# A change to a kernel

A Trainium2 kernel in raw Bass. Each change is traced through the code before it is run; then its result is given, and at the end why.

## The inputs

The reference program's inputs, by name, type and shape:

~~~text
x: float32 [8, 128, 256]
ctx_2048: float32 [8, 128, 256]
mask_Bx1x2048_fk1: float32 [8, 1, 256]
L0_attn_Wq: float32 [256, 2048]
L0_attn_Wk: float32 [256, 2048]
L0_attn_Wv: float32 [256, 4096]
L0_attn_Wo: float32 [4096, 256]
L0_attn_Wa: float32 [256, 16]
L0_attn_Wb: float32 [256, 16]
L0_attn_qcw: float32 [2048, 4]
L0_attn_qcb: float32 [2048]
L0_attn_kcw: float32 [2048, 4]
L0_attn_kcb: float32 [2048]
L0_attn_vcw: float32 [4096, 4]
L0_attn_vcb: float32 [4096]
L0_xattn_Wq: float32 [128, 128]
L0_xattn_bq: float32 [128]
L0_xattn_Wk: float32 [128, 128]
L0_xattn_bk: float32 [128]
L0_xattn_Wv: float32 [128, 128]
L0_xattn_bv: float32 [128]
L0_ffn_router_w: float32 [8, 256]
L0_ffn_shared_gate: float32 [176, 256]
L0_ffn_shared_up: float32 [176, 256]
L0_ffn_shared_down: float32 [256, 176]
L0_ffn_w_gate: float32 [8, 176, 256]
L0_ffn_w_up: float32 [8, 176, 256]
L0_ffn_w_down: float32 [8, 256, 176]
~~~

## The kernel

This version passes the check below. Parts that the changes do not touch are left out, as marked.

~~~python
from contextlib import ExitStack
import numpy as np
import concourse.bass as bass
from concourse import mybir
F32, F16, BF16 = mybir.dt.float32, mybir.dt.float16, mybir.dt.bfloat16
ACT = mybir.ActivationFunctionType
ALU = mybir.AluOpType
AX = mybir.AxisListType
P = 128
B, T, H = 8, 128, 256
CH = H // P
HK, DK, VE = 16, 128, 256
TAPS = 4
TILES = 2 + VE // P
G = 2
NB = B // G
TOK = NB * T
STEPS = HK * G
LOOPS = STEPS // 4 - 2
LEVELS = 7
XH, XD = 16, 8
NE, NI, NIH = 8, 176, 88
WT = NE * NI // P
CSCALE = 1024.0
WSCALE = 64.0
NEG = -1e30
EPS = 1e-5
XBIG = 1e6 * XD ** 0.5 / WSCALE
UNITS = B * 8
LAG = 6
US = NB * T + T // 2
# ... lines 32 to 54 left out
    spread = np.zeros((2 * NE, WT * P), np.float32)
# ... lines 56 to 61 left out
    def __init__(self, i, c):
        self.i, self.c = i, c
    def at(self, d):
        return Step(self.i, self.c + d)
    def valid(self):
        return self.i is not None or 0 <= self.c < STEPS
    def count(self, per, upto):
        return per * self.c + upto if self.i is None else self.i * (4 * per) + (per * self.c + upto)
    @property
    def head(self):
        return self.c // 2 if self.i is None else self.i * 2 + self.c // 2
    @property
    def group(self):
        return self.c % 2
def need(eng, sem, value):
    if isinstance(value, int) and value <= 0:
        return
    eng.wait_ge(sem, value)
# ... lines 80 to 87 left out
def build(nc, d, out):
    with ExitStack() as whole:
        def sem(name):
            return whole.enter_context(nc.semaphore(name))
        def sb(name, shape, dt, ctx=whole):
            return ctx.enter_context(nc.sbuf_tensor(name, shape, dt))
        psum = whole.enter_context(nc.psum_tensor("psum", [P, 8, 512], F32))
        bank = [psum[:, n, :] for n in range(4)]
        quad = psum[:, 4:8, :]
        x1 = sb("x1", [P, B, H], F32)
        xn = sb("xn", [P, B, H], F32)
        ident = sb("ident", [P, P], F32)
        ident16 = sb("ident16", [P, P], F16)
# ... lines 101 to 155 left out
        rows = lb("rows", [P, P], BF16)
# ... lines 157 to 185 left out
        def fb(name, shape, dt):
            return sb(name, shape, dt, late)
        wgb = fb("wgb", [P, CH, WT, P], BF16)
        wub = fb("wub", [P, CH, WT, P], BF16)
        wdb = fb("wdb", [P, WT, H], BF16)
        spread = fb("spread", [2 * NE, WT, P], F16)
# ... lines 192 to 205 left out
        ft = fb("ft", [P, CH, B * T], F32)
        ftb = fb("ftb", [P, CH, B * T], BF16)
        sgt = fb("sgt", [P, CH, NI], F32)
        sut = fb("sut", [P, CH, NI], F32)
        sdt = fb("sdt", [NIH, 2, H], F32)
        rwt = fb("rwt", [P, CH, NE], F32)
        iota8 = fb("iota8", [P, NE], F32)
        logit = fb("logit", [P, B, NE], F32)
        expl = fb("expl", [P, B, NE], F32)
        nmax = fb("nmax", [P, B], F32)
        esum = fb("esum", [P, B], F32)
        ersum = fb("ersum", [P, B], F32)
        top = fb("top", [P, B, 8], F32)
        topi = fb("topi", [P, B, 8], mybir.dt.uint32)
        topf = fb("topf", [P, B, 8], F32)
        hot = fb("hot", [P, 2, B, NE], F32)
        comb = fb("comb", [P, B, NE], F32)
        combs = fb("combs", [P, B, 2, NE], F16)
        combt = fb("combt", [2 * NE, B * T], F16)
        sig = fb("sig", [P, 2, TOK], F32)
        hu = fb("hu", [P, 2, TOK], F32)
        he = fb("he", [P, 3, TOK], BF16)
        sigf = fb("sigf", [NIH, 2, TOK], F32)
        hs = fb("hs", [NIH, G, 2, TOK], F32)
# ... lines 230 to 233 left out
        x_loaded, consts_loaded, xattn_loaded, experts_loaded, ffn_loaded, stored = [sem(n) for n in names]
        consts_cast, eps_set, tables_loaded = sem("consts_cast"), sem("eps_set"), sem("tables_loaded")
        stats_done, aggr_done, lnvar_done, rstd_done, xn_done = [sem(n) for n in ("stats_done", "aggr_done", "lnvar_done", "rstd_done", "xn_done")]
# ... lines 237 to 254 left out
        xdone, result = sem("xdone"), sem("result")
# ... lines 256 to 258 left out
                   "e_psum", "e_done", "o_psum", "den_ln", "den_exp", "den_masked", "av_sb", "av_moved", "o_scaled", "late_set", "v_wide")
        (x_masked, q_psum, q_high, q_stack, max_psum, max_done, max_scaled, max_split, row_psum, q_full,
         e_psum, e_done, o_psum, den_ln, den_exp, den_masked, av_sb, av_moved, o_scaled, late_set, v_wide) = [sem(n) for n in x_names]
        f_names = ("ft_psum", "ft_sb", "ftb_sb", "lg_psum", "lg_sb", "lg_max", "lg_exp", "route", "comb_split", "comb_psum", "comb_rows", "sh_psum",
                   "sh_sig", "sh_h", "gu_psum", "gate_sig", "gated", "cb_psum", "he_done", "down_done", "f_psum", "acc_step")
        (ft_psum, ft_sb, ftb_sb, lg_psum, lg_sb, lg_max, lg_exp, route, comb_split, comb_psum, comb_rows, sh_psum,
         sh_sig, sh_h, gu_psum, gate_sig, gated, cb_psum, he_done, down_done, f_psum, acc_step) = [sem(n) for n in f_names]
        ubank = [bank[0], bank[1]]
        ebank = [bank[2], bank[3]]
        bt, bx, ctk, cx = [quad[:, n, :] for n in range(4)]
        rowsp = ebank[0].bitcast(BF16)[:, 0:P]
        normp = ebank[1][:, 0:2 * NB]
        pairs = [psum[:, 2 * n:2 * n + 2, :] for n in range(3)]
# ... lines 272 to 277 left out
                order.append(("exp", n - LAG))
        place = {unit: n for n, unit in enumerate(order)}
        def pair_of(kind, n):
            return pairs[place[kind, n] % 3]
        def freed(kind, n):
            before = place[kind, n] - 3
            return order[before] if before >= 0 else None
        block = whole.enter_context(nc.Block())
        @block.sync
        def _(sp):
            for b in range(B):
                sp.dma_start(x1[:, b, :], x_in[:, b, :]).then_inc(x_loaded, 16)
            sp.dma_start(ident[:], d["ident"]).then_inc(consts_loaded, 16)
            sp.dma_start(tri[:], d["tri"]).then_inc(consts_loaded, 16)
            sp.dma_start(levels[:], d["levels"]).then_inc(consts_loaded, 16)
            sp.dma_start(wab[:, :, 0:HK], d["L0_attn_Wa"].rearrange("(c p) n -> p c n", p=P)).then_inc(consts_loaded, 16)
            sp.dma_start(wab[:, :, HK:], d["L0_attn_Wb"].rearrange("(c p) n -> p c n", p=P)).then_inc(consts_loaded, 16)
            sp.dma_start(cw[:], d["conv_w"]).then_inc(consts_loaded, 16)
            sp.dma_start(cb[:], d["conv_b"]).then_inc(consts_loaded, 16)
            def load_w(h):
                hs_ = bass.ds(h * DK, DK)
                sp.dma_start(wraw[:, 0], d["L0_attn_Wk"].rearrange("(c p) n -> p c n", p=P)[:, :, hs_]).then_inc(w_loaded, 16)
                sp.dma_start(wraw[:, 1], d["L0_attn_Wq"].rearrange("(c p) n -> p c n", p=P)[:, :, hs_]).then_inc(w_loaded, 16)
                for v in range(2):
                    sp.dma_start(wraw[:, 2 + v], d["L0_attn_Wv"].rearrange("(c p) n -> p c n", p=P)[:, :, bass.ds(h * VE + v * P, P)]).then_inc(w_loaded, 16)
            def load_wo(h, ring):
                sp.dma_start(wo[:, ring], d["L0_attn_Wo"].rearrange("(v p) n -> p v n", p=P)[:, bass.ds(h * 2, 2), :]).then_inc(wo_loaded[ring], 16)
            def slot(k):
                a = k.at(2)
                if k.i is None and k.c == 1:
                    sp.wait_ge(gate_psum, 1)
                    sp.wait_ge(xt_low, B)
                    sp.dma_start(ctxs, d["ctx_2048"].rearrange("b p s -> p b s")).then_inc(ctx_loaded, 16)
                if k.c % 2 == 0:
                    if k.i is None and k.c == -2:
                        load_w(0)
                        load_wo(0, 0)
                    nxt = k.at(4)
                    if nxt.valid():
                        need(sp, w_split, nxt.head)
                        load_w(nxt.head)
                        if nxt.c // 2 >= 2:
                            sp.wait_ge(z_psum, nxt.at(-4).count(2, 4))
                        load_wo(nxt.head, (nxt.c // 2) % 2)
            slots(sp, slot)
            def move_rows(b):
                sp.wait_ge(av_sb, b + 1)
                need(sp, o_scaled, b - 1)
                for kind in (1, 0):
                    for p in range(0, P, 2 * XD):
                        r, cb = p // 32, p // 16 % 2
                        sp.dma_start(moved[p:p + 16, b % 2, kind], avs[32 * r + 16 * kind:32 * r + 16 * kind + 16, b % 2, cb * H:(cb + 1) * H]).then_inc(av_moved, 16)
            sp.wait_ge(late_set, 2)
            for b in range(B):
                move_rows(b)
            sp.wait_ge(xdone, B)
            for dst, name in ((sgt, "shared_gate_t"), (sut, "shared_up_t"), (rwt, "router_t")):
                sp.dma_start(dst[:], d[name].rearrange("(c p) n -> p c n", p=P)).then_inc(ffn_loaded, 16)
            sp.dma_start(sdt[:], d["shared_down_t"].rearrange("(c p) n -> p c n", p=NIH)).then_inc(ffn_loaded, 16)
            sp.dma_start(iota8[:], d["iota8"]).then_inc(ffn_loaded, 16)
            sp.dma_start(spread[:], d["spread"]).then_inc(ffn_loaded, 16)
            for b in range(B):
                sp.wait_ge(result, b // 2 + 1)
                sp.dma_start(out_v[:, b, :], x1[:, b, :]).then_inc(stored, 16)
            sp.wait_ge(stored, 16 * B)
        @block.gpsimd
        def _(pool):
# ... lines 345 to 353 left out
            pool.wait_ge(consts_loaded, 16 * 7)
            g.tensor_copy(ident16[:], ident[:]).then_inc(consts_cast, 1)
            g.tensor_copy(identb[:], ident[:]).then_inc(consts_cast, 1)
            g.tensor_scalar(ident64[:], ident[:], 64.0, None, ALU.mult).then_inc(consts_cast, 1)
            g.tensor_scalar(cw[:], cw[:], 1.0 / WSCALE, None, ALU.mult).then_inc(conv_scaled, 1)
            for dst, src in ((maskrow[:], d["mask_row"].partition_broadcast(P)),
# ... lines 360 to 491 left out
            def weigh(b):
                pool.wait_ge(den_exp, b + 1)
                need(pool, o_scaled, b - 1)
                g.tensor_tensor(rmask[:, b % 2], rden[:, b % 2], maskrow[:, b], ALU.mult).then_inc(den_masked, 1)
                pool.wait_ge(den_masked, b + 1)
                need(pool, xdone, b - 1)
                g.tensor_tensor(oadd[:, b % 2], moved[:, b % 2, 0], rmask[:, b % 2], ALU.mult).then_inc(o_scaled, 1)
# ... lines 499 to 526 left out
            for b in range(B):
                pool.wait_ge(xn_done, 2 * B + b + 1)
                g.tensor_tensor(x1[:, b], x1[:, b], xn[:, b], ALU.add).then_inc(acc_step, 1)
        def norm_act(act, n, bs):
            act.wait_ge(aggr_done, (0, B, B, 2 * B)[n] + bs.stop)
            if n == 0:
                act.wait_ge(eps_set, 1)
            nc.scalar.activation(lnv[:, bs], mv[:, bs, 1], ACT.Ln, bias=epsc[:, 0:1]).then_inc(lnvar_done, 1)
            act.wait_ge(lnvar_done, n + 1)
            nc.scalar.activation(rstd[:, bs], lnv[:, bs], ACT.Exp, scale=-0.5).then_inc(rstd_done, 1)
        @block.scalar
        def _(act):
            s = nc.scalar
            norm_act(act, 0, slice(0, B))
            for b in range(B):
                act.wait_ge(xt_psum, b + 1)
                s.activation(xt[:, :, b * T:(b + 1) * T], bank[b % 2][:, 0:H].rearrange("p (c t) -> p c t", c=CH), ACT.Copy).then_inc(xt_full, 1)
                act.wait_ge(xt_full, b + 1)
                s.activation(xth[:, :, b * T:(b + 1) * T], xt[:, :, b * T:(b + 1) * T], ACT.Copy).then_inc(xt_high, 1)
            act.wait_ge(gate_step, 1)
            s.activation(ga[:], gz[:], ACT.Abs).then_inc(gate_act, 1)
            act.wait_ge(gate_act, 1)
            s.activation(ga[:], ga[:], ACT.Exp, scale=-1.0).then_inc(gate_act, 1)
            act.wait_ge(gate_act, 2)
            s.activation(ga[:], ga[:], ACT.Ln, bias=1.0).then_inc(gate_act, 1)
# ... lines 552 to 666 left out
            def q_split(h):
                act.wait_ge(q_psum, h + 1)
                need(act, q_stack, h - 1)
                s.activation(qh[:, h % 2], misc, ACT.Copy).then_inc(q_high, 1)
            def weights(n):
# ... lines 672 to 674 left out
                s.activation(et[:, gq % 4, 2 * rp:2 * rp + 2].rearrange("p r a t -> p (r a t)"), pair_of("exp", n).rearrange("p r n -> p (r n)"),
                             ACT.Exp, scale=XD ** -0.5).then_inc(e_done, 1)
            def gather(b):
                act.wait_ge(o_psum, 4 * b + 4)
                need(act, av_moved, 256 * (b - 1))
                s.activation(avs[:, b % 2], avb, ACT.Copy).then_inc(av_sb, 1)
            def inverse(b):
                act.wait_ge(av_moved, 256 * (b + 1))
                need(act, den_exp, b)
                s.activation(lden[:], moved[:, b % 2, 1], ACT.Ln).then_inc(den_ln, 1)
                act.wait_ge(den_ln, b + 1)
                need(act, den_masked, b - 1)
                s.activation(rden[:, b % 2], lden[:], ACT.Exp, scale=-1.0).then_inc(den_exp, 1)
            q_split(0)
            q_split(1)
            for n in range(UNITS + LAG):
                if n >= LAG:
# ... lines 692 to 696 left out
                    inverse(m // 8)
                if n >= 4 and n % 4 == 0 and n // 4 + 1 < 2 * B:
                    q_split(n // 4 + 1)
            gather(B - 1)
            inverse(B - 1)
            norm_act(act, 3, slice(0, B))
            for b in range(B):
                act.wait_ge(ft_psum, b + 1)
                cols = slice(b * T, (b + 1) * T)
                s.activation(ft[:, :, cols], bank[b % 2][:, 0:H].rearrange("p (c t) -> p c t", c=CH), ACT.Copy).then_inc(ft_sb, 1)
                act.wait_ge(ft_sb, b + 1)
                s.activation(ftb[:, :, cols], ft[:, :, cols], ACT.Copy).then_inc(ftb_sb, 1)
            act.wait_ge(lg_max, 2)
            s.activation(expl[:], logit[:], ACT.Exp).then_inc(lg_exp, 1)
            for n in range(2 * G):
                act.wait_ge(sh_psum, n + 1)
                need(act, sh_h, n - 1)
                s.activation(sigf[:, n % 2], psum[0:NIH, 4 + n % 2, :], ACT.Sigmoid).then_inc(sh_sig, 1)
            act.wait_ge(comb_psum, 1)
            s.activation(combt[:], bank[2].bitcast(F16)[0:2 * NE, :], ACT.Copy).then_inc(comb_rows, 1)
            for n in range(G * WT):
                act.wait_ge(gu_psum, n + 1)
                need(act, gated, n - 1)
                s.activation(sig[:, n % 2], psum[:, 4 + n % 2, :], ACT.Sigmoid).then_inc(gate_sig, 1)
        def moments(dve, n, bs):
            v = nc.vector
            done = (0, B, B, 2 * B)[n]
            for b in range(bs.start, bs.stop):
                if n == 0:
                    dve.wait_ge(x_loaded, 16 * B)
                elif n < 3:
                    dve.wait_ge(added, (STEPS - 2 + n) * 2)
                else:
                    dve.wait_ge(xdone, b + 1)
                v.bn_stats(stats[:, b], x1[:, b]).then_inc(stats_done, 1)
            for b in range(bs.start, bs.stop):
                dve.wait_ge(stats_done, done + b + 1)
                v.bn_aggr(mv[:, b], stats[:, b]).then_inc(aggr_done, 1)
        def normalize(dve, n, bs):
            v = nc.vector
            dve.wait_ge(rstd_done, n + 1)
            for b in range(bs.start, bs.stop):
                v.tensor_scalar(xn[:, b], x1[:, b], mv[:, b, 0:1], rstd[:, b:b + 1], ALU.subtract, ALU.mult).then_inc(xn_done, 1)
        @block.vector
        def _(dve):
# ... lines 742 to 931 left out
            def q_full_(h):
                dve.wait_ge(row_psum, h + 1)
                q = qst[:, h % 4].rearrange("p g n -> p (g n)")
                v.tensor_tensor(q, q, misc.bitcast(F16)[:, 0:2 * H], ALU.add).then_inc(q_full, 1)
            def q_stack_(h):
                dve.wait_ge(q_high, h + 1)
                need(dve, e_psum, 4 * (h - 3))
                v.scalar_tensor_tensor(out=qst[:, h % 4].rearrange("p g n -> p (g n)"), in0=qh[:, h % 2], scalar=stackcol[:, 0:1], in1=misc,
                                       op0=ALU.mult, op1=ALU.add).then_inc(q_stack, 1)
            def maxima(n):
                h, g2, rp = n // 4, n // 2 % 2, n % 2
                dve.wait_ge(max_psum, n + 1)
                need(dve, max_scaled, h - 1)
                v.tensor_reduce(mx[:, h % 2, g2, 2 * rp:2 * rp + 2].rearrange("p r a -> p (r a)"),
                                pair_of("max", n).rearrange("p r (a s) -> p (r a) s", a=2), AX.X, ALU.max).then_inc(max_done, 1)
            q_stack_(0)
            normalize(dve, 2, slice(NB, B))
            q_stack_(1)
            for n in range(UNITS + LAG + 12):
# ... lines 951 to 953 left out
                    q_full_(n // 4 - 1)
                if n >= 4 and n % 4 == 0 and n // 4 + 1 < 2 * B:
                    q_stack_(n // 4 + 1)
            moments(dve, 3, slice(0, B))
            normalize(dve, 3, slice(0, B))
            def shared_h(n):
                dve.wait_ge(sh_sig, n + 1)
                v.tensor_tensor(hs[:, n // 2, n % 2], psum[0:NIH, 6 + n % 2, :], sigf[:, n % 2], ALU.mult).then_inc(sh_h, 1)
            dve.wait_ge(lg_psum, 1)
            dve.wait_ge(ffn_loaded, 96)
            v.tensor_copy(logit[:].rearrange("p b e -> p (b e)"), bank[2][:, 0:B * NE]).then_inc(lg_sb, 1)
            dve.wait_ge(lg_sb, 1)
            v.tensor_reduce(nmax[:], logit[:], AX.X, ALU.max).then_inc(lg_max, 1)
            dve.wait_ge(lg_max, 1)
            v.tensor_tensor(logit[:], logit[:], nmax[:].unsqueeze(2).to_broadcast([P, B, NE]), ALU.subtract).then_inc(lg_max, 1)
            dve.wait_ge(lg_exp, 1)
            v.tensor_reduce(esum[:], expl[:], AX.X, ALU.add).then_inc(route, 1)
            dve.wait_ge(route, 1)
            v.reciprocal(ersum[:], esum[:]).then_inc(route, 1)
            dve.wait_ge(route, 2)
            v.tensor_tensor(expl[:], expl[:], ersum[:].unsqueeze(2).to_broadcast([P, B, NE]), ALU.mult).then_inc(route, 1)
            dve.wait_ge(route, 3)
            for b in range(B):
                v.max(top[:, b], expl[:, b]).then_inc(route, 1)
            shared_h(0)
            for b in range(B):
                dve.wait_ge(route, 4 + b)
                v.max_index(topi[:, b], top[:, b], expl[:, b]).then_inc(route, 1)
            dve.wait_ge(route, 3 + 2 * B)
            shared_h(1)
            v.tensor_copy(topf[:], topi[:]).then_inc(route, 1)
            dve.wait_ge(route, 4 + 2 * B)
            for n in range(2):
                v.tensor_tensor(hot[:, n], iota8[:].unsqueeze(1).to_broadcast([P, B, NE]), topf[:, :, n:n + 1].to_broadcast([P, B, NE]), ALU.is_equal).then_inc(route, 1)
            dve.wait_ge(route, 6 + 2 * B)
            v.tensor_tensor(hot[:, 0], hot[:, 0], hot[:, 1], ALU.add).then_inc(route, 1)
            dve.wait_ge(route, 7 + 2 * B)
            v.scalar_tensor_tensor(out=comb[:], in0=expl[:], scalar=CSCALE, in1=hot[:, 0], op0=ALU.mult, op1=ALU.mult).then_inc(route, 1)
            shared_h(2)
            dve.wait_ge(route, 8 + 2 * B)
            v.tensor_copy(combs[:, :, 0], comb[:]).then_inc(comb_split, 1)
            dve.wait_ge(comb_split, 1)
            v.tensor_tensor(combs[:, :, 1], comb[:], combs[:, :, 0], ALU.subtract).then_inc(comb_split, 1)
            shared_h(3)
            def gate(n):
                dve.wait_ge(gate_sig, n + 1)
                need(dve, he_done, n - 1)
                v.tensor_tensor(hu[:, n % 2], psum[:, 6 + n % 2, :], sig[:, n % 2], ALU.mult).then_inc(gated, 1)
            def weigh(n):
                dve.wait_ge(gated, n + 1)
                dve.wait_ge(cb_psum, n + 1)
                need(dve, down_done, n - 2 - (n - 3 >= WT - 1))
                if n - 3 >= WT - 1:
                    dve.wait_ge(f_psum, 2)
                v.tensor_tensor(he[:, n % 3], psum[:, 2 + n % 2, :], hu[:, n % 2], ALU.mult).then_inc(he_done, 1)
            def add_ffn(gr):
                for jj in range(2):
                    bs = slice(gr * NB + 2 * jj, gr * NB + 2 * jj + 2)
                    dve.wait_ge(f_psum, 2 * gr + jj + 1)
                    dve.wait_ge(acc_step, gr * NB + 2 * jj + 2)
                    v.tensor_tensor(x1[:, bs], x1[:, bs], psum[:, jj, :].rearrange("p (j n) -> p j n", j=2), ALU.add).then_inc(result, 1)
            gate(0)
            for n in range(G * WT):
                if n + 1 < G * WT:
                    gate(n + 1)
                weigh(n)
                if n == WT + 1:
                    add_ffn(0)
            add_ffn(1)
        @block.tensor
        def _(pe):
# ... lines 1025 to 1028 left out
            for b in range(B):
                pe.wait_ge(xn_done, b + 1)
                need(pe, xt_full, b - 1)
                for c in range(CH):
# ... lines 1033 to 1293 left out
            def q_proj(h, g2):
                b, hh = h // 2, h % 2
                if g2 == 0:
                    pe.wait_ge(x_masked, b + 1)
                    need(pe, q_stack, h)
                    if h >= 3:
                        pe.wait_ge(q_full, h - 2)
                o = misc[:, g2 * H:(g2 + 1) * H]
                t.matmul(o, wqs[:, 2 * hh + g2], xm[:, b], start=True, stop=False)
                mm = t.matmul(o, bias5[0:4, 0, 2 * hh + g2], mask5[0:4, b], start=False, stop=True)
                if g2 == 1:
                    mm.then_inc(q_psum, 1)
            def top_scores(n):
                h, g2, rp = n // 4, n // 2 % 2, n % 2
                b, gq = h // 2, h % 2 * 2 + g2
                pe.wait_ge(q_stack, h + 1)
                pair_free("max", n)
                for tt in range(2):
                    for rr in range(2):
                        ps = slice(32 * (2 * rp + rr), 32 * (2 * rp + rr) + 32)
                        mm = t.matmul(pair_of("max", n)[:, rr, tt * H:(tt + 1) * H], qst[ps, h % 4, g2, tt * P:(tt + 1) * P], kst[ps, b, gq, :], start=True, stop=True)
                mm.then_inc(max_psum, 1)
# ... lines 1316 to 1334 left out
            def values(gn, st):
                b, gq = gn // 4, gn % 4
                if st == 0:
                    pe.wait_ge(e_done, 2 * gn + 2)
                    if gq == 0:
                        pe.wait_ge(v_wide, 4 * b + 4)
# ... lines 1341 to 1349 left out
            for h in range(2):
                for g2 in range(2):
                    q_proj(h, g2)
            for n in range(UNITS + LAG + 3):
                if n < UNITS:
                    top_scores(n)
                if LAG <= n < UNITS + LAG:
                    energies(n - LAG)
# ... lines 1358 to 1363 left out
                    q_proj(n // 4 + 2, 0)
                if n >= 4 and n % 4 == 0 and n // 4 + 1 < 2 * B:
                    q_proj(n // 4 + 1, 1)
            pe.wait_ge(ffn_loaded, 96)
            pe.wait_ge(experts_loaded, 48)
            for b in range(B):
                pe.wait_ge(xn_done, 2 * B + b + 1)
                need(pe, ft_sb, b - 1)
                for c in range(CH):
                    mm = t.transpose(bank[b % 2][:, c * P:(c + 1) * P], xn[:, b, c * P:(c + 1) * P], ident[:])
                mm.then_inc(ft_psum, 1)
            for b in range(B):
                pe.wait_ge(ft_sb, b + 1)
                for c in range(CH):
                    mm = t.matmul(bank[2][:, b * NE:(b + 1) * NE], ft[:, c, b * T:(b + 1) * T], rwt[:, c, :], start=(c == 0), stop=(c == CH - 1))
            mm.then_inc(lg_psum, 1)
            pe.wait_ge(ftb_sb, B)
            def shared_up(n):
                cols = slice(n // 2 * TOK, (n // 2 + 1) * TOK)
                rows = slice(n % 2 * NIH, (n % 2 + 1) * NIH)
                need(pe, sh_h, n - 1)
                for c in range(CH):
                    t.matmul(psum[0:NIH, 4 + n % 2, :], sgt[:, c, rows], ft[:, c, cols], start=(c == 0), stop=(c == CH - 1))
                for c in range(CH):
                    mm = t.matmul(psum[0:NIH, 6 + n % 2, :], sut[:, c, rows], ft[:, c, cols], start=(c == 0), stop=(c == CH - 1))
                mm.then_inc(sh_psum, 1)
            def gate_up(n):
                cols = slice(n // WT * TOK, (n // WT + 1) * TOK)
                if n < 2:
                    pe.wait_ge(sh_h, 3 + n)
                need(pe, gated, n - 1)
                for w_, o in ((wgb, 4), (wub, 6)):
                    for c in range(CH):
                        mm = t.matmul(psum[:, o + n % 2, :], w_[:, c, n % WT, :], ftb[:, c, cols], start=(c == 0), stop=(c == CH - 1))
                mm.then_inc(gu_psum, 1)
            def turn_comb():
                pe.wait_ge(comb_split, 2)
                for b in range(B):
                    mm = t.transpose(bank[2].bitcast(F16)[0:2 * NE, b * T:(b + 1) * T], combs[:, b].rearrange("p a e -> p (a e)"), ident16[:])
                mm.then_inc(comb_psum, 1)
            def spread_comb(n):
                cols = slice(n // WT * TOK, (n // WT + 1) * TOK)
                if n == 0:
                    pe.wait_ge(comb_rows, 1)
                need(pe, he_done, n - 1)
                t.matmul(psum[:, 2 + n % 2, :], spread[:, n % WT, :], combt[:, cols], start=True, stop=True).then_inc(cb_psum, 1)
            def shared_down(gr):
                pe.wait_ge(sh_h, 2 * gr + 2)
                need(pe, result, 2 * gr)
                for j in range(NB):
                    for ih in range(2):
                        t.matmul(psum[:, j // 2, (j % 2) * H:(j % 2 + 1) * H], hs[:, gr, ih, j * T:(j + 1) * T], sdt[:, ih, :],
                                 start=(j % 2 == 0 and ih == 0), stop=False, skip_group_check=True)
            def down(n):
                pe.wait_ge(he_done, n + 1)
                last = n % WT == WT - 1
                for j in range(NB):
                    mm = t.matmul(psum[:, j // 2, (j % 2) * H:(j % 2 + 1) * H], he[:, n % 3, j * T:(j + 1) * T], wdb[:, n % WT, :],
                                  start=False, stop=last, skip_group_check=True)
                    if last and j % 2 == 1:
                        mm.then_inc(f_psum, 1)
                if not last:
                    mm.then_inc(down_done, 1)
            for n in range(2 * G):
                shared_up(n)
            gate_up(0)
            gate_up(1)
            turn_comb()
            for n in range(G * WT + 2):
                if 2 <= n < G * WT:
                    gate_up(n)
                if n < G * WT:
                    spread_comb(n)
                if n >= 2:
                    if (n - 2) % WT == 0:
                        shared_down((n - 2) // WT)
                    down(n - 2)
def kernel(**inputs):
    import concourse.bacc as bacc
# ... lines 1443 to 1447 left out
    def heads(v, n):
        return v.reshape(HK, n, P, -1).transpose(2, 0, 1, 3)
# ... lines 1450 to 1482 left out
    for n, v in host.items():
        v = np.ascontiguousarray(v)
        arrays["in_" + n] = v
        d[n] = nc.dram_tensor("in_" + n, v.shape, mybir.dt.from_np(v.dtype), kind="ExternalInput").ap()
    out = nc.dram_tensor("out_0", (B, T, H), F32, kind="ExternalOutput").ap()
# ... lines 1488 to 1491 left out
~~~

## The check

Each version is built for the chip and then run in the instruction-level simulator with its race detector on. The run must end, and the outputs must be finite and agree with the reference within bounds. A version can fail by a data race, a semaphore race, a deadlock, NaN or inf, wrong values, a read of memory that it has not written, or a refusal by the build. The simulator fills memory that was never written with NaN and refuses most reads of bytes that still belong to an earlier tile.

## Change 1, to the kernel above

~~~diff
--- before.py
+++ after.py
@@ -210,18 +210,18 @@
         sdt = fb("sdt", [NIH, 2, H], F32)
         rwt = fb("rwt", [P, CH, NE], F32)
         iota8 = fb("iota8", [P, NE], F32)
-        logit = fb("logit", [P, B, NE], F32)
-        expl = fb("expl", [P, B, NE], F32)
-        nmax = fb("nmax", [P, B], F32)
-        esum = fb("esum", [P, B], F32)
-        ersum = fb("ersum", [P, B], F32)
-        top = fb("top", [P, B, 8], F32)
-        topi = fb("topi", [P, B, 8], mybir.dt.uint32)
-        topf = fb("topf", [P, B, 8], F32)
-        hot = fb("hot", [P, 2, B, NE], F32)
-        comb = fb("comb", [P, B, NE], F32)
-        combs = fb("combs", [P, B, 2, NE], F16)
-        combt = fb("combt", [2 * NE, B * T], F16)
+        logit = fb("logit", [P, G, NB, NE], F32)
+        expl = fb("expl", [P, G, NB, NE], F32)
+        nmax = fb("nmax", [P, G, NB], F32)
+        esum = fb("esum", [P, G, NB], F32)
+        ersum = fb("ersum", [P, G, NB], F32)
+        top = fb("top", [P, G, NB, 8], F32)
+        topi = fb("topi", [P, G, NB, 8], mybir.dt.uint32)
+        topf = fb("topf", [P, G, NB, 8], F32)
+        hot = fb("hot", [P, G, 2, NB, NE], F32)
+        comb = fb("comb", [P, G, NB, NE], F32)
+        combs = fb("combs", [P, G, NB, 2, NE], F16)
+        combt = fb("combt", [2 * NE, G, TOK], F16)
         sig = fb("sig", [P, 2, TOK], F32)
         hu = fb("hu", [P, 2, TOK], F32)
         he = fb("he", [P, 3, TOK], BF16)
@@ -259,10 +259,11 @@
                    "e_psum", "e_done", "o_psum", "den_ln", "den_exp", "den_masked", "av_sb", "av_moved", "o_scaled", "late_set", "v_wide")
         (x_masked, q_psum, q_high, q_stack, max_psum, max_done, max_scaled, max_split, row_psum, q_full,
          e_psum, e_done, o_psum, den_ln, den_exp, den_masked, av_sb, av_moved, o_scaled, late_set, v_wide) = [sem(n) for n in x_names]
-        f_names = ("ft_psum", "ft_sb", "ftb_sb", "lg_psum", "lg_sb", "lg_max", "lg_exp", "route", "comb_split", "comb_psum", "comb_rows", "sh_psum",
+        f_names = ("ft_psum", "ft_sb", "ftb_sb", "lg_psum", "lg_sb", "comb_split", "comb_psum", "comb_rows", "sh_psum",
                    "sh_sig", "sh_h", "gu_psum", "gate_sig", "gated", "cb_psum", "he_done", "down_done", "f_psum", "acc_step")
-        (ft_psum, ft_sb, ftb_sb, lg_psum, lg_sb, lg_max, lg_exp, route, comb_split, comb_psum, comb_rows, sh_psum,
+        (ft_psum, ft_sb, ftb_sb, lg_psum, lg_sb, comb_split, comb_psum, comb_rows, sh_psum,
          sh_sig, sh_h, gu_psum, gate_sig, gated, cb_psum, he_done, down_done, f_psum, acc_step) = [sem(n) for n in f_names]
+        lg_max, lg_exp, route = [[sem("%s_g%d" % (n, gr)) for gr in range(G)] for n in ("lg_max", "lg_exp", "route")]
         ubank = [bank[0], bank[1]]
         ebank = [bank[2], bank[3]]
         bt, bx, ctk, cx = [quad[:, n, :] for n in range(4)]
@@ -278,10 +279,16 @@
                 order.append(("exp", n - LAG))
         place = {unit: n for n, unit in enumerate(order)}
         def pair_of(kind, n):
+            if kind == "exp" and n > UNITS - LAG:
+                return pairs[2 - (UNITS - n) % 2]
             return pairs[place[kind, n] % 3]
         def freed(kind, n):
+            if kind == "exp" and n > UNITS - LAG:
+                return ("exp", n - 2)
             before = place[kind, n] - 3
             return order[before] if before >= 0 else None
+        tbank = ([psum[:, 0, :], psum[:, 1, :]], [psum[:, 2, :], psum[:, 3, :]])
+        lbank = (psum[:, 7, :], psum[:, 2, :])
         block = whole.enter_context(nc.Block())
         @block.sync
         def _(sp):
@@ -328,14 +335,13 @@
                         r, cb = p // 32, p // 16 % 2
                         sp.dma_start(moved[p:p + 16, b % 2, kind], avs[32 * r + 16 * kind:32 * r + 16 * kind + 16, b % 2, cb * H:(cb + 1) * H]).then_inc(av_moved, 16)
             sp.wait_ge(late_set, 2)
-            for b in range(B):
-                move_rows(b)
-            sp.wait_ge(xdone, B)
             for dst, name in ((sgt, "shared_gate_t"), (sut, "shared_up_t"), (rwt, "router_t")):
                 sp.dma_start(dst[:], d[name].rearrange("(c p) n -> p c n", p=P)).then_inc(ffn_loaded, 16)
             sp.dma_start(sdt[:], d["shared_down_t"].rearrange("(c p) n -> p c n", p=NIH)).then_inc(ffn_loaded, 16)
             sp.dma_start(iota8[:], d["iota8"]).then_inc(ffn_loaded, 16)
             sp.dma_start(spread[:], d["spread"]).then_inc(ffn_loaded, 16)
+            for b in range(B):
+                move_rows(b)
             for b in range(B):
                 sp.wait_ge(result, b // 2 + 1)
                 sp.dma_start(out_v[:, b, :], x1[:, b, :]).then_inc(stored, 16)
@@ -528,7 +534,7 @@
                 pool.wait_ge(xn_done, 2 * B + b + 1)
                 g.tensor_tensor(x1[:, b], x1[:, b], xn[:, b], ALU.add).then_inc(acc_step, 1)
         def norm_act(act, n, bs):
-            act.wait_ge(aggr_done, (0, B, B, 2 * B)[n] + bs.stop)
+            act.wait_ge(aggr_done, (0, B, B, 2 * B, 2 * B)[n] + bs.stop)
             if n == 0:
                 act.wait_ge(eps_set, 1)
             nc.scalar.activation(lnv[:, bs], mv[:, bs, 1], ACT.Ln, bias=epsc[:, 0:1]).then_inc(lnvar_done, 1)
@@ -685,6 +691,20 @@
                 act.wait_ge(den_ln, b + 1)
                 need(act, den_masked, b - 1)
                 s.activation(rden[:, b % 2], lden[:], ACT.Exp, scale=-1.0).then_inc(den_exp, 1)
+            def route_exp(gr):
+                act.wait_ge(lg_max[gr], 2)
+                s.activation(expl[:, gr], logit[:, gr], ACT.Exp).then_inc(lg_exp[gr], 1)
+            def comb_copy(gr):
+                act.wait_ge(comb_psum, gr + 1)
+                s.activation(combt[:, gr], lbank[gr].bitcast(F16)[0:2 * NE, 0:TOK], ACT.Copy).then_inc(comb_rows, 1)
+            def shared_sig(n):
+                act.wait_ge(sh_psum, n + 1)
+                need(act, sh_h, n - 1)
+                s.activation(sigf[:, n % 2], psum[0:NIH, 5 - n % 2, :], ACT.Sigmoid).then_inc(sh_sig, 1)
+            def gate_sigmoid(n):
+                act.wait_ge(gu_psum, n + 1)
+                need(act, gated, n - 1)
+                s.activation(sig[:, n % 2], psum[:, 4 + n % 2, :], ACT.Sigmoid).then_inc(gate_sig, 1)
             q_split(0)
             q_split(1)
             for n in range(UNITS + LAG):
@@ -697,30 +717,28 @@
                     inverse(m // 8)
                 if n >= 4 and n % 4 == 0 and n // 4 + 1 < 2 * B:
                     q_split(n // 4 + 1)
+                if n == 53:
+                    norm_act(act, 3, slice(0, NB))
+                if n == UNITS + 3:
+                    route_exp(0)
+                if n == UNITS + 5:
+                    comb_copy(0)
             gather(B - 1)
             inverse(B - 1)
-            norm_act(act, 3, slice(0, B))
-            for b in range(B):
-                act.wait_ge(ft_psum, b + 1)
-                cols = slice(b * T, (b + 1) * T)
-                s.activation(ft[:, :, cols], bank[b % 2][:, 0:H].rearrange("p (c t) -> p c t", c=CH), ACT.Copy).then_inc(ft_sb, 1)
-                act.wait_ge(ft_sb, b + 1)
-                s.activation(ftb[:, :, cols], ft[:, :, cols], ACT.Copy).then_inc(ftb_sb, 1)
-            act.wait_ge(lg_max, 2)
-            s.activation(expl[:], logit[:], ACT.Exp).then_inc(lg_exp, 1)
-            for n in range(2 * G):
-                act.wait_ge(sh_psum, n + 1)
-                need(act, sh_h, n - 1)
-                s.activation(sigf[:, n % 2], psum[0:NIH, 4 + n % 2, :], ACT.Sigmoid).then_inc(sh_sig, 1)
-            act.wait_ge(comb_psum, 1)
-            s.activation(combt[:], bank[2].bitcast(F16)[0:2 * NE, :], ACT.Copy).then_inc(comb_rows, 1)
-            for n in range(G * WT):
-                act.wait_ge(gu_psum, n + 1)
-                need(act, gated, n - 1)
-                s.activation(sig[:, n % 2], psum[:, 4 + n % 2, :], ACT.Sigmoid).then_inc(gate_sig, 1)
+            for n in range(WT):
+                gate_sigmoid(n)
+            norm_act(act, 4, slice(NB, B))
+            shared_sig(0)
+            shared_sig(1)
+            route_exp(1)
+            shared_sig(2)
+            shared_sig(3)
+            comb_copy(1)
+            for n in range(WT, G * WT):
+                gate_sigmoid(n)
         def moments(dve, n, bs):
             v = nc.vector
-            done = (0, B, B, 2 * B)[n]
+            done = (0, B, B, 2 * B, 2 * B)[n]
             for b in range(bs.start, bs.stop):
                 if n == 0:
                     dve.wait_ge(x_loaded, 16 * B)
@@ -944,6 +962,51 @@
                 need(dve, max_scaled, h - 1)
                 v.tensor_reduce(mx[:, h % 2, g2, 2 * rp:2 * rp + 2].rearrange("p r a -> p (r a)"),
                                 pair_of("max", n).rearrange("p r (a s) -> p (r a) s", a=2), AX.X, ALU.max).then_inc(max_done, 1)
+            def features(gr):
+                for j in range(NB):
+                    b = gr * NB + j
+                    cols = slice(b * T, (b + 1) * T)
+                    dve.wait_ge(ft_psum, gr * NB + j // 2 * 2 + 2)
+                    v.tensor_copy(ft[:, :, cols], tbank[gr][j // 2][:, j % 2 * H:(j % 2 + 1) * H].rearrange("p (c t) -> p c t", c=CH)).then_inc(ft_sb, 1)
+                dve.wait_ge(ft_sb, (gr + 1) * NB)
+                cols = slice(gr * TOK, (gr + 1) * TOK)
+                v.tensor_copy(ftb[:, :, cols], ft[:, :, cols]).then_inc(ftb_sb, 1)
+            def scores(gr):
+                if gr == 0:
+                    dve.wait_ge(ffn_loaded, 96)
+                dve.wait_ge(lg_psum, gr + 1)
+                v.tensor_copy(logit[:, gr].rearrange("p b e -> p (b e)"), lbank[gr][:, 0:NB * NE]).then_inc(lg_sb, 1)
+                dve.wait_ge(lg_sb, gr + 1)
+                v.tensor_reduce(nmax[:, gr], logit[:, gr], AX.X, ALU.max).then_inc(lg_max[gr], 1)
+                dve.wait_ge(lg_max[gr], 1)
+                v.tensor_tensor(logit[:, gr], logit[:, gr], nmax[:, gr].unsqueeze(2).to_broadcast([P, NB, NE]), ALU.subtract).then_inc(lg_max[gr], 1)
+            def choose(gr):
+                done, e = route[gr], expl[:, gr]
+                dve.wait_ge(lg_exp[gr], 1)
+                v.tensor_reduce(esum[:, gr], e, AX.X, ALU.add).then_inc(done, 1)
+                dve.wait_ge(done, 1)
+                v.reciprocal(ersum[:, gr], esum[:, gr]).then_inc(done, 1)
+                dve.wait_ge(done, 2)
+                v.tensor_tensor(e, e, ersum[:, gr].unsqueeze(2).to_broadcast([P, NB, NE]), ALU.mult).then_inc(done, 1)
+                dve.wait_ge(done, 3)
+                for j in range(NB):
+                    v.max(top[:, gr, j], expl[:, gr, j]).then_inc(done, 1)
+                for j in range(NB):
+                    dve.wait_ge(done, 4 + j)
+                    v.max_index(topi[:, gr, j], top[:, gr, j], expl[:, gr, j]).then_inc(done, 1)
+                dve.wait_ge(done, 3 + 2 * NB)
+                v.tensor_copy(topf[:, gr], topi[:, gr]).then_inc(done, 1)
+                dve.wait_ge(done, 4 + 2 * NB)
+                for n in range(2):
+                    v.tensor_tensor(hot[:, gr, n], iota8[:].unsqueeze(1).to_broadcast([P, NB, NE]), topf[:, gr, :, n:n + 1].to_broadcast([P, NB, NE]), ALU.is_equal).then_inc(done, 1)
+                dve.wait_ge(done, 6 + 2 * NB)
+                v.tensor_tensor(hot[:, gr, 0], hot[:, gr, 0], hot[:, gr, 1], ALU.add).then_inc(done, 1)
+                dve.wait_ge(done, 7 + 2 * NB)
+                v.scalar_tensor_tensor(out=comb[:, gr], in0=e, scalar=CSCALE, in1=hot[:, gr, 0], op0=ALU.mult, op1=ALU.mult).then_inc(done, 1)
+                dve.wait_ge(done, 8 + 2 * NB)
+                v.tensor_copy(combs[:, gr, :, 0], comb[:, gr]).then_inc(comb_split, 1)
+                dve.wait_ge(comb_split, 2 * gr + 1)
+                v.tensor_tensor(combs[:, gr, :, 1], comb[:, gr], combs[:, gr, :, 0], ALU.subtract).then_inc(comb_split, 1)
             q_stack_(0)
             normalize(dve, 2, slice(NB, B))
             q_stack_(1)
@@ -954,57 +1017,24 @@
                     q_full_(n // 4 - 1)
                 if n >= 4 and n % 4 == 0 and n // 4 + 1 < 2 * B:
                     q_stack_(n // 4 + 1)
-            moments(dve, 3, slice(0, B))
-            normalize(dve, 3, slice(0, B))
+                if n == 51:
+                    moments(dve, 3, slice(0, NB))
+                if n == 55:
+                    normalize(dve, 3, slice(0, NB))
+            features(0)
+            scores(0)
+            choose(0)
             def shared_h(n):
                 dve.wait_ge(sh_sig, n + 1)
                 v.tensor_tensor(hs[:, n // 2, n % 2], psum[0:NIH, 6 + n % 2, :], sigf[:, n % 2], ALU.mult).then_inc(sh_h, 1)
-            dve.wait_ge(lg_psum, 1)
-            dve.wait_ge(ffn_loaded, 96)
-            v.tensor_copy(logit[:].rearrange("p b e -> p (b e)"), bank[2][:, 0:B * NE]).then_inc(lg_sb, 1)
-            dve.wait_ge(lg_sb, 1)
-            v.tensor_reduce(nmax[:], logit[:], AX.X, ALU.max).then_inc(lg_max, 1)
-            dve.wait_ge(lg_max, 1)
-            v.tensor_tensor(logit[:], logit[:], nmax[:].unsqueeze(2).to_broadcast([P, B, NE]), ALU.subtract).then_inc(lg_max, 1)
-            dve.wait_ge(lg_exp, 1)
-            v.tensor_reduce(esum[:], expl[:], AX.X, ALU.add).then_inc(route, 1)
-            dve.wait_ge(route, 1)
-            v.reciprocal(ersum[:], esum[:]).then_inc(route, 1)
-            dve.wait_ge(route, 2)
-            v.tensor_tensor(expl[:], expl[:], ersum[:].unsqueeze(2).to_broadcast([P, B, NE]), ALU.mult).then_inc(route, 1)
-            dve.wait_ge(route, 3)
-            for b in range(B):
-                v.max(top[:, b], expl[:, b]).then_inc(route, 1)
-            shared_h(0)
-            for b in range(B):
-                dve.wait_ge(route, 4 + b)
-                v.max_index(topi[:, b], top[:, b], expl[:, b]).then_inc(route, 1)
-            dve.wait_ge(route, 3 + 2 * B)
-            shared_h(1)
-            v.tensor_copy(topf[:], topi[:]).then_inc(route, 1)
-            dve.wait_ge(route, 4 + 2 * B)
-            for n in range(2):
-                v.tensor_tensor(hot[:, n], iota8[:].unsqueeze(1).to_broadcast([P, B, NE]), topf[:, :, n:n + 1].to_broadcast([P, B, NE]), ALU.is_equal).then_inc(route, 1)
-            dve.wait_ge(route, 6 + 2 * B)
-            v.tensor_tensor(hot[:, 0], hot[:, 0], hot[:, 1], ALU.add).then_inc(route, 1)
-            dve.wait_ge(route, 7 + 2 * B)
-            v.scalar_tensor_tensor(out=comb[:], in0=expl[:], scalar=CSCALE, in1=hot[:, 0], op0=ALU.mult, op1=ALU.mult).then_inc(route, 1)
-            shared_h(2)
-            dve.wait_ge(route, 8 + 2 * B)
-            v.tensor_copy(combs[:, :, 0], comb[:]).then_inc(comb_split, 1)
-            dve.wait_ge(comb_split, 1)
-            v.tensor_tensor(combs[:, :, 1], comb[:], combs[:, :, 0], ALU.subtract).then_inc(comb_split, 1)
-            shared_h(3)
             def gate(n):
                 dve.wait_ge(gate_sig, n + 1)
                 need(dve, he_done, n - 1)
-                v.tensor_tensor(hu[:, n % 2], psum[:, 6 + n % 2, :], sig[:, n % 2], ALU.mult).then_inc(gated, 1)
+                v.tensor_tensor(hu[:, n % 2], psum[:, 7 - n % 2, :], sig[:, n % 2], ALU.mult).then_inc(gated, 1)
             def weigh(n):
                 dve.wait_ge(gated, n + 1)
                 dve.wait_ge(cb_psum, n + 1)
-                need(dve, down_done, n - 2 - (n - 3 >= WT - 1))
-                if n - 3 >= WT - 1:
-                    dve.wait_ge(f_psum, 2)
+                need(dve, down_done, n - 2)
                 v.tensor_tensor(he[:, n % 3], psum[:, 2 + n % 2, :], hu[:, n % 2], ALU.mult).then_inc(he_done, 1)
             def add_ffn(gr):
                 for jj in range(2):
@@ -1013,12 +1043,26 @@
                     dve.wait_ge(acc_step, gr * NB + 2 * jj + 2)
                     v.tensor_tensor(x1[:, bs], x1[:, bs], psum[:, jj, :].rearrange("p (j n) -> p j n", j=2), ALU.add).then_inc(result, 1)
             gate(0)
-            for n in range(G * WT):
+            for n in range(WT):
+                if n + 1 < WT:
+                    gate(n + 1)
+                weigh(n)
+                if n == 6:
+                    moments(dve, 4, slice(NB, B))
+            normalize(dve, 4, slice(NB, B))
+            shared_h(0)
+            shared_h(1)
+            features(1)
+            scores(1)
+            add_ffn(0)
+            choose(1)
+            shared_h(2)
+            shared_h(3)
+            gate(WT)
+            for n in range(WT, G * WT):
                 if n + 1 < G * WT:
                     gate(n + 1)
                 weigh(n)
-                if n == WT + 1:
-                    add_ffn(0)
             add_ffn(1)
         @block.tensor
         def _(pe):
@@ -1350,7 +1394,39 @@
             for h in range(2):
                 for g2 in range(2):
                     q_proj(h, g2)
+            def turn_features(gr):
+                if gr == 0:
+                    pe.wait_ge(max_done, UNITS)
+                    pe.wait_ge(ffn_loaded, 96)
+                else:
+                    pe.wait_ge(he_done, WT)
+                for j in range(NB):
+                    b = gr * NB + j
+                    pe.wait_ge(xn_done, 2 * B + b + 1)
+                    for c in range(CH):
+                        o = j % 2 * H + c * P
+                        mm = t.transpose(tbank[gr][j // 2][:, o:o + P], xn[:, b, c * P:(c + 1) * P], ident[:])
+                    mm.then_inc(ft_psum, 1)
+            def router(gr):
+                pe.wait_ge(ft_sb, (gr + 1) * NB)
+                if gr == 0:
+                    pe.wait_ge(q_full, 2 * B)
+                for j in range(NB):
+                    b = gr * NB + j
+                    for c in range(CH):
+                        mm = t.matmul(lbank[gr][:, j * NE:(j + 1) * NE], ft[:, c, b * T:(b + 1) * T], rwt[:, c, :], start=(c == 0), stop=(c == CH - 1))
+                mm.then_inc(lg_psum, 1)
+            def turn_comb(gr):
+                pe.wait_ge(comb_split, 2 * gr + 2)
+                pe.wait_ge(lg_sb, gr + 1)
+                for j in range(NB):
+                    mm = t.transpose(lbank[gr].bitcast(F16)[0:2 * NE, j * T:(j + 1) * T], combs[:, gr, j].rearrange("p a e -> p (a e)"), ident16[:])
+                mm.then_inc(comb_psum, 1)
             for n in range(UNITS + LAG + 3):
+                if n == UNITS + 2:
+                    turn_features(0)
+                if n == UNITS + 4:
+                    router(0)
                 if n < UNITS:
                     top_scores(n)
                 if LAG <= n < UNITS + LAG:
@@ -1364,79 +1440,83 @@
                     q_proj(n // 4 + 2, 0)
                 if n >= 4 and n % 4 == 0 and n // 4 + 1 < 2 * B:
                     q_proj(n // 4 + 1, 1)
-            pe.wait_ge(ffn_loaded, 96)
-            pe.wait_ge(experts_loaded, 48)
-            for b in range(B):
-                pe.wait_ge(xn_done, 2 * B + b + 1)
-                need(pe, ft_sb, b - 1)
-                for c in range(CH):
-                    mm = t.transpose(bank[b % 2][:, c * P:(c + 1) * P], xn[:, b, c * P:(c + 1) * P], ident[:])
-                mm.then_inc(ft_psum, 1)
-            for b in range(B):
-                pe.wait_ge(ft_sb, b + 1)
-                for c in range(CH):
-                    mm = t.matmul(bank[2][:, b * NE:(b + 1) * NE], ft[:, c, b * T:(b + 1) * T], rwt[:, c, :], start=(c == 0), stop=(c == CH - 1))
-            mm.then_inc(lg_psum, 1)
-            pe.wait_ge(ftb_sb, B)
             def shared_up(n):
                 cols = slice(n // 2 * TOK, (n // 2 + 1) * TOK)
                 rows = slice(n % 2 * NIH, (n % 2 + 1) * NIH)
                 need(pe, sh_h, n - 1)
+                if n < 2:
+                    pe.wait_ge(gated, WT - 1 + n)
                 for c in range(CH):
-                    t.matmul(psum[0:NIH, 4 + n % 2, :], sgt[:, c, rows], ft[:, c, cols], start=(c == 0), stop=(c == CH - 1))
+                    t.matmul(psum[0:NIH, 5 - n % 2, :], sgt[:, c, rows], ft[:, c, cols], start=(c == 0), stop=(c == CH - 1))
                 for c in range(CH):
                     mm = t.matmul(psum[0:NIH, 6 + n % 2, :], sut[:, c, rows], ft[:, c, cols], start=(c == 0), stop=(c == CH - 1))
                 mm.then_inc(sh_psum, 1)
             def gate_up(n):
                 cols = slice(n // WT * TOK, (n // WT + 1) * TOK)
-                if n < 2:
-                    pe.wait_ge(sh_h, 3 + n)
+                if n == 0:
+                    pe.wait_ge(experts_loaded, 48)
+                    pe.wait_ge(ftb_sb, 1)
+                    pe.wait_ge(e_done, UNITS)
+                    pe.wait_ge(comb_rows, 1)
+                if n == 1:
+                    pe.wait_ge(av_sb, B)
+                if n == WT:
+                    pe.wait_ge(ftb_sb, 2)
+                if WT <= n < WT + 2:
+                    pe.wait_ge(sh_h, 3 + n - WT)
                 need(pe, gated, n - 1)
-                for w_, o in ((wgb, 4), (wub, 6)):
+                for w_, o in ((wgb, 4 + n % 2), (wub, 7 - n % 2)):
                     for c in range(CH):
-                        mm = t.matmul(psum[:, o + n % 2, :], w_[:, c, n % WT, :], ftb[:, c, cols], start=(c == 0), stop=(c == CH - 1))
+                        mm = t.matmul(psum[:, o, :], w_[:, c, n % WT, :], ftb[:, c, cols], start=(c == 0), stop=(c == CH - 1))
                 mm.then_inc(gu_psum, 1)
-            def turn_comb():
-                pe.wait_ge(comb_split, 2)
-                for b in range(B):
-                    mm = t.transpose(bank[2].bitcast(F16)[0:2 * NE, b * T:(b + 1) * T], combs[:, b].rearrange("p a e -> p (a e)"), ident16[:])
-                mm.then_inc(comb_psum, 1)
             def spread_comb(n):
-                cols = slice(n // WT * TOK, (n // WT + 1) * TOK)
-                if n == 0:
-                    pe.wait_ge(comb_rows, 1)
+                if n % WT == 0:
+                    pe.wait_ge(comb_rows, n // WT + 1)
                 need(pe, he_done, n - 1)
-                t.matmul(psum[:, 2 + n % 2, :], spread[:, n % WT, :], combt[:, cols], start=True, stop=True).then_inc(cb_psum, 1)
+                t.matmul(psum[:, 2 + n % 2, :], spread[:, n % WT, :], combt[:, n // WT], start=True, stop=True).then_inc(cb_psum, 1)
             def shared_down(gr):
                 pe.wait_ge(sh_h, 2 * gr + 2)
-                need(pe, result, 2 * gr)
                 for j in range(NB):
                     for ih in range(2):
-                        t.matmul(psum[:, j // 2, (j % 2) * H:(j % 2 + 1) * H], hs[:, gr, ih, j * T:(j + 1) * T], sdt[:, ih, :],
-                                 start=(j % 2 == 0 and ih == 0), stop=False, skip_group_check=True)
+                        mm = t.matmul(psum[:, j // 2, (j % 2) * H:(j % 2 + 1) * H], hs[:, gr, ih, j * T:(j + 1) * T], sdt[:, ih, :],
+                                      start=(gr == 1 and j % 2 == 0 and ih == 0), stop=(gr == 0 and ih == 1), skip_group_check=True)
+                    if gr == 0 and j % 2 == 1:
+                        mm.then_inc(f_psum, 1)
             def down(n):
                 pe.wait_ge(he_done, n + 1)
-                last = n % WT == WT - 1
+                last = n == G * WT - 1
                 for j in range(NB):
                     mm = t.matmul(psum[:, j // 2, (j % 2) * H:(j % 2 + 1) * H], he[:, n % 3, j * T:(j + 1) * T], wdb[:, n % WT, :],
-                                  start=False, stop=last, skip_group_check=True)
+                                  start=(n == 0 and j % 2 == 0), stop=last, skip_group_check=True)
                     if last and j % 2 == 1:
                         mm.then_inc(f_psum, 1)
                 if not last:
                     mm.then_inc(down_done, 1)
-            for n in range(2 * G):
-                shared_up(n)
-            gate_up(0)
-            gate_up(1)
-            turn_comb()
-            for n in range(G * WT + 2):
-                if 2 <= n < G * WT:
+            turn_comb(0)
+            for n in range(WT + 2):
+                if n < WT:
+                    gate_up(n)
+                    spread_comb(n)
+                if n >= 2:
+                    down(n - 2)
+            shared_up(0)
+            shared_up(1)
+            turn_features(1)
+            shared_down(0)
+            router(1)
+            shared_up(2)
+            shared_up(3)
+            gate_up(WT)
+            gate_up(WT + 1)
+            turn_comb(1)
+            pe.wait_ge(result, 2)
+            shared_down(1)
+            for n in range(WT, G * WT + 2):
+                if WT + 2 <= n < G * WT:
                     gate_up(n)
                 if n < G * WT:
                     spread_comb(n)
-                if n >= 2:
-                    if (n - 2) % WT == 0:
-                        shared_down((n - 2) // WT)
+                if n >= WT + 2:
                     down(n - 2)
 def kernel(**inputs):
     import concourse.bacc as bacc
~~~

### Trace

1. Hunks in diff order.
 - Buffers: routing tensors from `logit` to `combt` get a group axis. Their element counts are the same.
 - Semaphores: `lg_max`, `lg_exp` and `route` become two each.
 - PSUM map: `pair_of`/`freed` change for exp 59..63. `tbank` is banks 0,1 and 2,3; `lbank` is banks 7 and 2.
 - SP: six FFN loads move ahead of `move_rows`, losing `xdone >= B`.
 - ACT: helpers, `norm_act` 3 and 4, `route_exp(0)` at n=67, `comb_copy(0)` at n=69, then a new tail.
 - DVE: `features`, `scores`, `choose`; `moments` at 51, `normalize` at 55; a split expert loop.
 - PE: `turn_features(0)` at 66, `router(0)` at 68; banks 4..7 re-paired; shared down moved after group 0's experts.

2. Sizes and counts. WT = 8·176/128 = 11, UNITS = 64, LAG = 6. `combt` is [16, 2, 512], the same bytes as [16, 1024]. `topf[:, gr, :, n:n + 1]` is [P,4,1] and broadcasts to [P,4,8]. `combs[:, gr, j]` is [P,2,8], giving 16 transpose rows. Three semaphores are added net. Nothing grows in SBUF.

3. Do the tail pairs collide? max n sits at place 6+2(n-6): max62=118, exp56=119, max63=120, exp57=121, exp58=122. Modulo 3 that gives pair 0 for max63, pair 1 for exp57, pair 2 for exp58. exp59 → `2-(5%2)` = 1, freed by exp57. exp60 → 2, freed by exp58; 61→1, 62→2, 63→1. Each `("exp", n - 2)` names the previous user of that pair. Pair 0 (banks 0,1) ends at max63, and `pe.wait_ge(max_done, UNITS)` closes its reuse by `turn_features(0)`.

4. Normalization counts. `moments` 3 uses done=16 and b 0..3, so aggr 20; n=4 again uses 16 with b 4..7, so 24. `norm_act` waits 16+4 and 16+8. `lnvar_done` and `rstd_done` reach 4 then 5. `xn_done` reaches 20 then 24, matching `2 * B + b + 1`. The early overwrite of xn for b<4 follows `xdone` 4, after those batches finished their cross attention; its older readers in mask_x are not printed.

5. Can DVE n=51 or 55 block a cycle? At 51 it needs `xdone` 4, from Pool on batch 3, whose last unit is 31 (PE n=37, values shortly after). Later maxima are not inputs of that batch. ACT n=53 waits aggr 20 from DVE 51. DVE 55 first needs PE's max55, whose place minus 3 is exp47; ACT finishes `weights(47)` at n=53 before `norm_act`. No cycle there.

6. Does DVE reach `features(0)` before PE `router(0)` needs it? Only three lines are missing before `q_full_(n//4 - 1)`: room for the maxima condition, its call and the q_full condition. The last real DVE work is therefore `q_full_(15)` around n=64, which energies(60) needs anyway. After it come `features(0)`, `ft_psum` 2 and 4, `ft_sb` 4, then PE at 68.

7. ACT waits inside its loop. `route_exp(0)` at 67 follows `weights(61)` and needs PE n=68. PE 66 and 67 issue energies 60 and 61, freed by exp58 and exp59 from ACT 64 and 65. Could PE wait for `gather(6)` placed later on ACT? Its exact trip is left out. Values of batch 7 seem to start near PE n=65, between energies(59) and energies(60); a gather after ACT's wait on energies(60) would have locked the previous version too, so that placement is excluded. `comb_copy(0)` at 69 follows `weights(63)`, so PE can finish its loop and reach `turn_comb(0)`. That wait closes.

8. Group 0 PSUM. `router(0)` on bank 7 waits `q_full` 16. That bank 7 is misc and bank 6 is avb rests on unprinted aliases, matching the `q_full` and `av_sb` waits. `turn_comb(0)` waits `lg_sb` 1. `gate_up(0)` writes 4 and 7 after `e_done` 64 and `comb_rows` 1. `gate_up(1)` writes 5 and 6 after `av_sb` 8. Spreads use banks 2,3 after e_done 64. `down(0)` writes banks 0,1 after he_done 1, behind `ftb_sb` 1, itself behind `ft_sb` 4.

9. Accumulation flags. `down(0)` starts at j=0 (bank 0) and j=2 (bank 1). By the Trainium skill's PSUM page the start clears the whole bank's bits; j=1 and j=3 then overwrite. Downs 1..10 and `shared_down(0)` add. `f_psum` reaches 1 and 2 there. Group 1 starts in `shared_down(1)` after `result` 2, and n=21 raises f_psum to 3 and 4. The earlier last-down exception is gone and `down_done` covers 0..20. `weigh(11)` needs 9, exactly down(8) on ring 2. The largest need is 19, which is reached.

10. Shared and expert bank swap. `gate_up(9)` uses 5,6 and `gate_up(10)` 4,7. `shared_up(0)` writes 5,6 after gated 10; `shared_up(1)` writes 4,7 after gated 11. `shared_up(2)` repeats 5,6 and (3) repeats 4,7, waiting sh_h 1 and 2. `gate_up(11)` uses 5,6 after sh_h 3; `gate_up(12)` uses 4,7 after sh_h 4. ACT's `5 - n % 2` and DVE's `6 + n % 2` select the same banks as `shared_up`, and DVE's `7 - n % 2` in `gate` the same bank as `gate_up`.

11. Middle order.
 - DVE: weigh 0..10, `normalize` 4, shared_h 0,1, features 1, scores 1, add_ffn 0, choose 1, shared_h 2,3, gate 11.
 - ACT: gates 0..10, norm 4, sig 0,1, exp 1, sig 2,3, comb_copy 1.
 - PE: up 0,1, turn 1, down 0, router 1, up 2,3, gate_up 11,12, turn_comb 1.
 `moments` 4 after weigh(6) waits `xdone` 8; ACT's `gather(7)` and `inverse(7)` precede its gates. gate_up(11) awaits shared_h(2), which follows choose(1), and choose(1) needs no later PE item. No loop of waits forms.

12. Bank 2,3 reuse. `turn_features(1)` waits he_done 11, so all spreads are read. `router(1)` on bank 2 waits ft_sb 8. `turn_comb(1)` waits comb_split 4 and lg_sb 2. `spread_comb(11)` writes bank 3 and waits comb_rows 2; `spread_comb(12)` writes bank 2 after comb_copy(1). Bank collisions, which the skill's PSUM page warns of even for disjoint columns, are excluded by these waits.

13. Early FFN loads. `sgt`, `sut`, `rwt`, `sdt`, `iota8` and `spread` are late buffers and may cover bytes of the recurrent loop. Is `late_set` 2 enough for all of them? Its increments and the ended context are left out. `moved` already relies on it with `av_sb`, but the latter is a stronger chain. This stays open, with no printed conflict. The count 96 equals six loads, and both PE and DVE wait for it before reading them.

14. Output. `add_ffn` waits acc_step 2, 4, 6, 8; Pool adds b after `xn_done` 17+b. SP stores wait result b//2+1 up to 4, the final total.

15. Weighing. Bank swaps, ring counts and crossed queues close on printed waits. The riskiest new access is the early SP write of the FFN weights, closed only by `sp.wait_ge(late_set, 2)`; if it fails it would be a data race. A pass is the forecast.

Verdict before the run: it passes the check (chance of passing: 73 in 100).

### Result

The version passed the check.

## Why change 1 passed

A near version failed with a data race:

~~~text
PsumBankConflict: PSUM bank conflict (core 0): DVE READ(psum) and the earlier PE WRITE(psum) both use PSUM bank 0, partitions 0-31, and nothing orders them: the earlier instruction is PE instruction #6185 and engine DVE is only synchronized with PE instructions through #6183.
Prior Instruction I-8830 :  PE Matmult out=[dt.float32@psum_set+384:[[4096, 128], [1, 128]]] in=[dt.float32@ident_set:[[128, 128], [1, 128]], dt.float32@xn_set+384:[[2048, 128], [1, 128]]] start_tensor_calc=True stop_tensor_calc=True is_transpose=True tile_size=(128, 128) tile_position=(0, 0)  update:S[ft_psum]++1
[cut]
~~~

From that version to this one:

~~~diff
--- before.py
+++ after.py
@@ -701,5 +701,5 @@
                 act.wait_ge(sh_psum, n + 1)
                 need(act, sh_h, n - 1)
-                s.activation(sigf[:, n % 2], psum[0:NIH, 4 + n % 2, :], ACT.Sigmoid).then_inc(sh_sig, 1)
+                s.activation(sigf[:, n % 2], psum[0:NIH, 5 - n % 2, :], ACT.Sigmoid).then_inc(sh_sig, 1)
             def gate_sigmoid(n):
                 act.wait_ge(gu_psum, n + 1)
@@ -967,5 +967,5 @@
                     b = gr * NB + j
                     cols = slice(b * T, (b + 1) * T)
-                    dve.wait_ge(ft_psum, b + 1)
+                    dve.wait_ge(ft_psum, gr * NB + j // 2 * 2 + 2)
                     v.tensor_copy(ft[:, :, cols], tbank[gr][j // 2][:, j % 2 * H:(j % 2 + 1) * H].rearrange("p (c t) -> p c t", c=CH)).then_inc(ft_sb, 1)
                 dve.wait_ge(ft_sb, (gr + 1) * NB)
@@ -1027,5 +1027,5 @@
             def shared_h(n):
                 dve.wait_ge(sh_sig, n + 1)
-                v.tensor_tensor(hs[:, n // 2, n % 2], psum[0:NIH, 7 - n % 2, :], sigf[:, n % 2], ALU.mult).then_inc(sh_h, 1)
+                v.tensor_tensor(hs[:, n // 2, n % 2], psum[0:NIH, 6 + n % 2, :], sigf[:, n % 2], ALU.mult).then_inc(sh_h, 1)
             def gate(n):
                 dve.wait_ge(gate_sig, n + 1)
@@ -1446,9 +1446,9 @@
                 need(pe, sh_h, n - 1)
                 if n < 2:
-                    pe.wait_ge(gated, WT)
+                    pe.wait_ge(gated, WT - 1 + n)
                 for c in range(CH):
-                    t.matmul(psum[0:NIH, 4 + n % 2, :], sgt[:, c, rows], ft[:, c, cols], start=(c == 0), stop=(c == CH - 1))
+                    t.matmul(psum[0:NIH, 5 - n % 2, :], sgt[:, c, rows], ft[:, c, cols], start=(c == 0), stop=(c == CH - 1))
                 for c in range(CH):
-                    mm = t.matmul(psum[0:NIH, 7 - n % 2, :], sut[:, c, rows], ft[:, c, cols], start=(c == 0), stop=(c == CH - 1))
+                    mm = t.matmul(psum[0:NIH, 6 + n % 2, :], sut[:, c, rows], ft[:, c, cols], start=(c == 0), stop=(c == CH - 1))
                 mm.then_inc(sh_psum, 1)
             def gate_up(n):
~~~

The place most easily broken is `features(gr)`. `turn_features` packs two batches into one bank: `tbank[gr][j // 2]` at offset `j % 2 * H`, with `ft_psum` raised once per batch. For j=0 the DVE copy reads columns 0 to 255 of psum bank 0 while PE may still be transposing j=1 into columns 256 to 511 of the same bank.

The line that prevents it is `dve.wait_ge(ft_psum, gr * NB + j // 2 * 2 + 2)`. Its values are 2, 2, 4, 4 for group 0 and 6, 6, 8, 8 for group 1, so both batches of a bank are finished before either is read.

The near version waited `b + 1`, that is 1 for b=0. Its message shows that pair: a DVE read of bank 0 against a PE transpose from `xn_set+384` into `psum_set+384`, which is b=1, c=1, offset 256+128. DVE was synchronized only through #6183, two instructions before #6185, the end of b=0.

The deciding rule is that two engines may not touch one bank and 32-partition quadrant together, even in disjoint columns. The message and the Trainium skill's PSUM page both give it. In the earlier kernel each batch had its own bank, `bank[b % 2]`, with `need(pe, ft_sb, b - 1)`, so `b + 1` sufficed.

The trace in hindsight. The forecast was right, but no step tested the deciding wait. Step 6 lists "`ft_psum` 2 and 4" without asking why a wait of b+1 would fail, and step 12 credits bank safety to "these waits" for banks 2 and 3 without quoting the `ft_psum` line.

Step 10's pairing of banks 5,6 and 4,7 and its waits recount correctly.

Step 7 placed `gather` by inference, step 8 used the unprinted aliases of `misc` and `avb`, and step 13 left open the guard of the early loads. The pass shows that the checker found no race there; it settles nothing about the chip.

To carry over. When a change packs several producer steps into one PSUM bank and quadrant, check that the other engine's first read waits for the last write into that bank, not just for the columns it reads, or that the producer's later writes wait for that read.
